# A change to a kernel

A Trainium2 kernel in raw Bass for eight cores. Each change is traced through the code before it is run; then its result is given, and at the end why.

## The inputs

From the reference program:

~~~python
kernel_name = 'mk_adj_resnorm_d2_adj_256_ad6de9'
~~~

The reference program's inputs, by name, type and shape, before any split over the cores:

~~~text
x: float32 [16, 1024, 256]
adj: float32 [16, 1024, 1024]
L0_gnn_W1: float32 [5, 256, 512]
L0_gnn_b1: float32 [5, 512]
L0_gnn_W2: float32 [5, 512, 256]
L0_gnn_b2: float32 [5, 256]
L0_gnn_fusion_w: float32 [5]
L1_gnn_w_se: float32 [3, 256]
L1_gnn_b_se: float32 [3]
L1_gnn_conv1_w: float32 [256, 256, 1]
L1_gnn_bn1_g: float32 [256]
L1_gnn_bn1_b: float32 [256]
L1_gnn_bn1_m: float32 [256]
L1_gnn_bn1_v: float32 [256]
L1_gnn_conv2_w: float32 [256, 256, 17]
L1_gnn_bn2_g: float32 [256]
L1_gnn_bn2_b: float32 [256]
L1_gnn_bn2_m: float32 [256]
L1_gnn_bn2_v: float32 [256]
L1_gnn_w_msg: float32 [256, 256]
L1_gnn_b_msg: float32 [256]
L1_gnn_w_ih: float32 [768, 512]
L1_gnn_b_ih: float32 [768]
L1_gnn_w_hh: float32 [768, 256]
L1_gnn_b_hh: float32 [768]
~~~

## The kernel

This version passes the check below. Parts that the changes do not touch are left out, as marked.

~~~python
from contextlib import ExitStack
import numpy as np
import concourse.bass as bass
from concourse import mybir
P = 128
NCORES = 8
NB, N, D = 16, 1024, 256
B = NB // NCORES
DC = D // P
NT = N // P
H2 = N // 2
DH = 512
HC = DH // P
GROUPS = [list(range(25)), [0, 1, 2, 3, 4, 5, 6, 7, 8], [0, 9, 10, 11, 12, 13, 14],
          [6, 7, 8, 12, 13, 14], [3, 4, 5, 9, 10, 11]]
NG = len(GROUPS)
GN = 25
GP = 32
# ... lines 19 to 24 stand in the diff
W3 = 3 * D
# ... lines 26 to 31 left out
AX = mybir.AxisListType.X
# ... lines 33 to 37 left out
    def sem(self, name):
        return self.ctx.enter_context(self.nc.semaphore(f"{self.tag}_{name}"))
class Region:
    def __init__(self, nc, start, size):
        self.nc, self.end, self.limit = nc, start, start + size
    def sb(self, name, shape, dt=F32):
        at = self.end
        self.end += -(-4 * int(np.prod(shape[1:])) // 32) * 32
        assert self.end <= self.limit, (name, self.end - self.limit)
        return self.nc.alloc_sbuf_tensor_at(name, shape, dt, offset=at)
class Shared:
    pass
def products(nc, out, pairs, start=True, stop=True):
    last = None
    steps = [(a, b) for ah, al, bh, bl in pairs for a, b in ((ah, bh), (ah, bl), (al, bh))]
    for k, (a, b) in enumerate(steps):
        last = nc.tensor.matmul(out, a, b, start=start and k == 0, stop=stop and k == len(steps) - 1)
    return last
def whole_program(nc, t):
    with ExitStack() as ctx:
        m = Space(nc, ctx, "f")
        TAP_BYTES = 4 * DC * NPAIR * D
        STREAM_BYTES = 4 * 2 * DC * 2 * PQ
        SLOTS = 3
        at = [-(-nc.sbuf_base // 32) * 32]
        def region(size):
            at[0] += size
            return Region(nc, at[0] - size, size)
        f = Shared()
        x_place = region(2 * 4 * B * DC * N)
# ... lines 68 to 80 stand in the diff
        wlo = taps_place.sb("wlo", [P, 2, DC * 3, D], F32R)
        f.h = region(4 * 2 * DC * 4 * HQ)
        h4 = Region(nc, f.h.end, 4 * 2 * DC * 4 * HQ).sb("h4", [P, 2 * DC, 4, HQ])
# ... lines 84 to 92 left out
        sums_place = Region(nc, f.sums.end, 2 * 4 * DC * 2 * H2)
        M0 = sums_place.sb("M0", [P, DC, 2, H2])
        Y0 = sums_place.sb("Y0", [P, DC, 2, H2])
# ... lines 96 to 121 stand in the diff
        w1lo = w1_place.sb("w1lo", [P, DC, D], F32R)
# ... lines 123 to 127 left out
        ident = f.spare.sb("ident", [P, P])
        bn = f.spare.sb("bn", [P, 2, 4, DC])
        bnp = f.spare.sb("bnp", [P, 2, DC])
        scale = f.spare.sb("scale", [P, 2, DC])
        shift = f.spare.sb("shift", [P, 2, DC])
        minus_scale = f.spare.sb("minus_scale", [P, DC])
        half = f.half = f.spare.sb("half", [P, B * NT])
# ... lines 135 to 164 stand in the diff
        bag = m.sem("mean_var_done")
        fadd = m.sem("fused_added")
# ... lines 167 to 170 left out
        xhr = m.sem("x1T_hi_ready")
        xlr = m.sem("x1T_lo_ready")
        cw = m.sem("conv1_weights_split")
        c1 = m.sem("conv1_multiplied")
        hr = m.sem("h_ready")
# ... lines 176 to 199 left out
        START = {j: [(0, 0), (1, 1), (0, 3)] for j in (0, 1, 2)} | {3: [(1, 0), (0, 2), (1, 3)]}
        LAST_USE = [max(n for n, sm in enumerate(SUMS) if sm[2] == k) for k in range(ND)]
        OPS = [(n, odd, co) for n, sm in enumerate(SUMS) if n > 1 for odd in ADDS[sm[1]] for co in range(DC)]
# ... lines 203 to 209 stand in the diff
                 ((0, 1), range(0, 1), 16)]
        NU = len(UNITS)
        X1_STORES = 16 * sum(len(u[0]) for u in UNITS)
        def span(e):
            bs, ks, _n = UNITS[e]
            return slice(bs[0], bs[-1] + 1), slice(ks[0] * P, (ks[-1] + 1) * P)
        def part_of(bank, e):
# ... lines 217 to 236 stand in the diff
        f.taps_split, f.multiplied, f.streams, f.y_added, f.y_summed, f.Y_SUMS = wo, c2, dr, ya, sr, OPS_TO[NS - 1]
        nodes_sync, nodes_gpsimd, nodes_scalar, nodes_vector, nodes_tensor = nodes_stage(nc, t, m, f)
        with nc.Block() as block:
# ... lines 240 to 264 stand in the diff
                    sp.wait_ge(x1r, ready)
                    for b in bs:
                        at = slice(ks[0], ks[-1] + 1)
                        sp.dma_start(t["x1"][b][:, at, :], x1[:, b, at, :]).then_inc(x_st, 16)
                sp.wait_ge(x_st, X1_STORES)
                nodes_late()
            @block.gpsimd
# ... lines 272 to 278 stand in the diff
                def rstd_of(ph):
                    bs, ks = PHASES[ph]
                    at = (slice(None), slice(bs[0], bs[-1] + 1), slice(ks[0], ks[-1] + 1))
                    pool.wait_ge(vep, 2 * ph + 2)
                    h = half[:, 0:len(bs) * len(ks)].rearrange("p (b k) -> p b k", b=len(bs))
                    nc.gpsimd.tensor_tensor(rstd[at], veps[at], h, ALU.pow).then_inc(rst, 1)
                    pool.wait_ge(rst, 2 * ph + 1)
                    nc.gpsimd.tensor_tensor(offset[at], negmean[at], rstd[at], ALU.mult).then_inc(rst, 1)
                def sum_taps(a):
                    c = PS[a]
                    pool.wait_ge(wo, 4 * a + 1)
                    pool.dma_start(taps(c, 0), taps(c, 1), accum_op=ALU.add).then_inc(ts, 16)
# ... lines 291 to 303 stand in the diff
                    for b in range(B):
                        pool.wait_ge(yb, B * co + b + 1)
                        pool.dma_start(y[:, co, b, :], xlo[:, b, co, :].bitcast(F32), accum_op=ALU.add).then_inc(yi, 16)
# ... lines 307 to 310 left out
            def _(act):
# ... lines 312 to 325 left out
                def scale_x(ph):
                    act.wait_ge(rst, 2 * ph + 2)
                    for b, k in PHASE_TILES[ph]:
                        nc.scalar.activation(x1[:, b, k, :], x1[:, b, k, :], ACT.Identity, scale=rstd[:, b, k:k + 1],
                                             bias=offset[:, b, k:k + 1]).then_inc(x1r, 1)
                def high_x(e):
# ... lines 332 to 338 stand in the diff
                    for c in range(DC):
# ... lines 340 to 353 stand in the diff
                        ins = nc.scalar.activation(hT[:, k, e, :], bank[:, e * GR:(e + 1) * GR], ACT.Relu,
# ... lines 355 to 368 stand in the diff
                        if k == 0 and i == 0:
# ... lines 370 to 381 left out
                def begin_y(co, b):
                    if co == b == 0:
                        act.wait_ge(wo, 4)
                    nc.scalar.activation(y[:, co, b, :], xhi[:, b, co, :].bitcast(F32), ACT.Identity,
                                         bias=shift[:, 1, co:co + 1]).then_inc(yb, 1)
                (nodes_early, bias_s, hi_rows, exps, hi_msg, hi_A, weights_high, first_gate_weights,
# ... lines 388 to 421 stand in the diff
                for k in range(1, SLOTS):
# ... lines 423 to 453 left out
            def _(v):
# ... lines 455 to 457 left out
                def link(ins):
                    links[0] += 1
                    ins.then_inc(dve, 1)
                    v.wait_ge(dve, links[0])
                def norm(ph):
                    bs, ks = PHASES[ph]
                    at = (slice(None), slice(bs[0], bs[-1] + 1), slice(ks[0], ks[-1] + 1))
                    for b, k in PHASE_TILES[ph]:
                        nc.vector.bn_stats(stats[:, b, k, :], x1[:, b, k, :]).then_inc(bst, 1)
                    v.wait_ge(bst, TILES_TO[ph])
                    nc.vector.memset(mark[:, :], 0.0)
                    for b, k in PHASE_TILES[ph]:
                        nc.vector.bn_aggr(mv[:, b, k, :], stats[:, b, k, :]).then_inc(bag, 1)
                    v.wait_ge(bag, TILES_TO[ph])
                    nc.vector.tensor_scalar(veps[at], mv[at + (1,)], EPS, None, ALU.add).then_inc(vep, 1)
                    nc.vector.tensor_scalar(negmean[at], mv[at + (0,)], -1.0, None, ALU.mult).then_inc(vep, 1)
                def bn_coefficients():
# ... lines 475 to 479 left out
                    nc.vector.tensor_tensor(shift[:, :, :], bn[:, :, 2, :], scale[:, :, :], ALU.mult).then_inc(chain, 1)
                    v.wait_ge(chain, 3)
                    nc.vector.tensor_tensor(shift[:, :, :], bn[:, :, 1, :], shift[:, :, :], ALU.subtract).then_inc(chain, 1)
                    nc.vector.tensor_scalar(minus_scale[:, :], scale[:, 1, :], -1.0, None, ALU.mult).then_inc(chain, 1)
                def low_x(e):
# ... lines 485 to 506 stand in the diff
                    if a == 0:
                        v.wait_ge(gs, 1)
                    v.wait_ge(wo, 4 * a + 1)
                    nc.vector.tensor_tensor(taps(c, 0), taps(c, 0), taps(c, 2), ALU.add).then_inc(outer_r, 1)
# ... lines 511 to 538 left out
                def stream(k):
# ... lines 540 to 560 left out
                    elif j == 0:
                        nc.vector.tensor_tensor(to[:, :, :, lo], S[:, :, :, lo], S[:, :, :, hi], ALU.subtract).then_inc(dr, 1)
                    elif j == 1:
                        nc.vector.tensor_tensor(to[:, :, 0, lo], S[:, :, 1, lo], S[:, :, 0, hi], ALU.add)
                        nc.vector.tensor_tensor(to[:, :, 1, lo], S[:, :, 0, hi], S[:, :, 1, hi], ALU.add).then_inc(dr, 1)
                    else:
# ... lines 567 to 573 stand in the diff
                        v.wait_ge(mr0, 2 * DC)
# ... lines 575 to 577 left out
                    for odd, co in [(odd, co) for odd in ADDS[j] for co in range(DC)][ops]:
                        at = OPS.index((n, odd, co))
                        v.wait_ge(c2, DC * n + co + 1)
                        if at > 1:
                            v.wait_ge(sr, at - 1)
                        minus = j == 3 or (j == 2 and odd)
                        bank = pY[2 * (n % 2) + co][:, :]
# ... lines 585 to 591 stand in the diff
                        so_far = M0 if c == 0 and j in (0, 3) else to
                        nc.vector.tensor_tensor(to[:, co, odd, :], so_far[:, co, odd, :], bank,
                                                ALU.subtract if minus else ALU.add).then_inc(sr, 1)
                def add_up(p, co):
                    v.wait_ge(yi, 16 * B * DC)
                    v.wait_ge(sr, OPS_TO[7 if p == 0 else 3])
# ... lines 598 to 609 stand in the diff
                link(nc.vector.tensor_reduce(deg[:, :], A[:], axis=AX, op=ALU.add))
# ... lines 611 to 663 stand in the diff
                taps_low(1)
# ... lines 665 to 708 left out
            def _(pe):
                def transposes(e):
# ... lines 711 to 722 stand in the diff
                    bs, cols = span(e)
# ... lines 724 to 742 stand in the diff
                    fill = FILLS.index((step, k))
                    if fill >= 4:
                        await_read(*FILLS[fill - 4])
                def transpose_adj(k):
                    pe.wait_ge(il, 16)
                    pe.wait_ge(an, 1)
# ... lines 749 to 768 stand in the diff
                    await_read("H", k)
                    bank_free("S", k)
                    for e in range(HC):
                        ins = nc.tensor.matmul(bank_of("S", k)[0:GR, 0:D], hT[:, k, e, :], w2[k][:, e, :],
# ... lines 773 to 784 stand in the diff
# ... lines 785 to 789 left out
                    for ci in range(DC):
# ... lines 791 to 795 left out
                        for co in range(DC):
                            steps = []
                            for L in range(3):
# ... lines 799 to 803 left out
                                steps.append((whi[:, n % 2, 3 * ci + L, cs], wlo[:, n % 2, 3 * ci + L, cs], cols[0], cols[1]))
                            ins = products(nc, pY[2 * (n % 2) + co][:, :].rearrange("p (b w) -> p b w", b=B), steps,
# ... lines 806 to 826 stand in the diff
# ... lines 827 to 837 left out
def nodes_stage(nc, t, m, f):
    SR = 12
    LR = 16
    XK = 2 * DC
    xhi, xlo, y, half = f.xhi, f.xlo, f.y, f.half
# ... lines 843 to 849 left out
    rows = f.spare.sb("rows", [LR, 6])
# ... lines 851 to 867 left out
    adj = f.odd.sb("adj", [P, 4, H2])
    E = f.odd.sb("E", [P, 4, H2])
    x1 = f.odd.sb("n_x1", [P, 2, D])
# ... lines 871 to 889 left out
    ld = m.sem("n_constants_loaded")
# ... lines 891 to 894 left out
    bs = m.sem("n_biases_summed_by_dma")
# ... lines 896 to 945 left out
    NW, NM = len(WTS), 1 + DC
    wl = [m.sem(f"n_weights_staged{n}") for n in range(NW)]
# ... lines 948 to 1271 left out
        def norm(g_b, g_k):
            g = 8 * g_b + g_k
            v.wait_ge(g_p, g + 1)
            if not (first(g_b) and g_k < 2):
                v.wait_ge(o_st[g_k % 2], 64 * g_b + 16 * (g_k // 2))
            nc.vector.tensor_scalar(outt[:, g_k % 2, :], res[:, :], mv[:, 0:1], rstd[:, :],
                                    ALU.subtract, ALU.mult).then_inc(o_r, 1)
# ... lines 1279 to 1331 left out
    def tensor(pe):
# ... lines 1333 to 1436 left out
        def late():
            for b in range(B):
                body(b)
            for k in range(4, NT):
                gate_rz(B - 1, k)
# ... lines 1442 to 1448 stand in the diff
    t["x1"] = nc.dram_tensor("x1_scratch", (B, P, NT, D), F32, kind="Internal").ap()
    whole_program(nc, t)
# ... lines 1451 to 1463 stand in the diff
    rows = np.zeros((16, 6), np.float32)
    rows[0:6, 0] = 1
    rows[6:12, 1] = 1
    rows[12:14, 2] = 1
    rows[14, 0] = rows[15, 1] = 1
    rows[[0, 1, 2, 6, 7, 8], 3] = 2
    rows[[3, 4, 5, 9, 10, 11], 4] = 2
    rows[12, 3] = rows[13, 4] = 1
# ... lines 1472 to 1474 left out
def layout(i, c):
    def parts(w):
        return np.ascontiguousarray(w.reshape(-1, P, w.shape[-1]).transpose(1, 0, 2))
# ... lines 1478 to 1483 stand in the diff
    for q in range(B):
        l0_adj[q, :GN, q, :GN] = adj[q, :GN, :GN]
    bn = np.stack([np.stack([i[f"L1_gnn_bn{k}_{f}"].reshape(DC, P) for f in "gbmv"]) for k in (1, 2)])
# ... lines 1487 to 1503 stand in the diff
        "b_ih": rep(i["L1_gnn_b_ih"]), "b_hh": rep(i["L1_gnn_b_hh"]), "b_msg": rep(i["L1_gnn_b_msg"]),
    }
def kernel(**inputs):
# ... lines 1507 to 1510 left out
    for core in range(NCORES):
# ... lines 1512 to 1516 left out
    t = {k: nc.dram_tensor(f"in_{k}", in_maps[0][f"in_{k}"].shape, F32, kind="ExternalInput").ap() for k in INPUTS}
    t["out"] = nc.dram_tensor("out", (B, P, NT, D), F32, kind="ExternalOutput").ap()
# ... lines 1519 to 1522 stand in the diff
~~~

## The check

Each version is built for the chip and then run in the instruction-level simulator with its race detector on. The run must end, and the outputs must be finite and agree with the reference within bounds. A version can fail by a data race, a semaphore race, a deadlock, NaN or inf, wrong values, a read of memory that it has not written, or a refusal by the build. The simulator fills memory that was never written with NaN and refuses most reads of bytes that still belong to an earlier tile. The race detector takes semaphore waits and drains, with what follows from them, as order. Queue order serves between TensorE's matmuls and transposes, except in the row-tile case below; on another engine it does not order a compute instruction's write after an earlier compute instruction's read, whatever the distance. It also counts as data races, when nothing orders them, two engines on one PSUM bank and 32-partition quadrant, reads included; two matmuls from different row tiles of one tiling mode into one bank and quadrant; and two Pool instructions in which different Q7 cores both read or both write the same 16 partitions, the cores being counted from each operand's start partition. A wait on an engine's compute instruction covers its earlier compute instructions. Most reads of SBUF or PSUM bytes last written under another tensor's name are refused, padding included.

## Change 1, to the kernel above

~~~diff
--- before.py
+++ after.py
@@ -19,6 +19,8 @@
 GR = B * GP
 TAPS, PAD = 17, 8
 NPAIR = (TAPS + 1) // 2
+NL = DC * 3
+WR = P // 4
 PQ = (N + 2 * PAD) // 4
 HQ = PQ + 2
 EPS = 1e-5
@@ -68,13 +70,12 @@
         xhi = f.xhi = x_place.sb("xhi", [P, B, DC, N], F32R)
         xlo = f.xlo = x_place.sb("xlo", [P, B, DC, N], F32R)
         pair_place = region(TAP_BYTES)
-        pairs = Region(nc, pair_place.end, TAP_BYTES).sb("pairs", [P, DC, NPAIR, D])
+        pairs = Region(nc, pair_place.end, TAP_BYTES).sb("pairs", [P, 3, NL, D])
         y = f.y = Region(nc, pair_place.end, TAP_BYTES).sb("y", [P, DC, B, N])
         f.ylo = pair_place.sb("ylo", [P, DC, B, N], F32R)
-        w2_place = Region(nc, pair_place.end - 4 * DC * B * N, TAP_BYTES)
         f.even, f.odd = region(TAP_BYTES), region(TAP_BYTES)
-        even = Region(nc, f.even.end, TAP_BYTES).sb("even", [P, DC, NPAIR, D])
-        odd = Region(nc, f.odd.end, TAP_BYTES).sb("odd", [P, DC, NPAIR, D])
+        even = Region(nc, f.even.end, TAP_BYTES).sb("even", [P, 3, NL, D])
+        odd = Region(nc, f.odd.end, TAP_BYTES).sb("odd", [P, 3, NL, D])
         f.taps = region(4 * 4 * DC * 3 * D)
         taps_place = Region(nc, f.taps.end, 4 * 4 * DC * 3 * D)
         whi = taps_place.sb("whi", [P, 2, DC * 3, D], F32R)
@@ -96,26 +97,25 @@
         g = Region(nc, early_at, f.sums.end - early_at)
         x1 = Region(nc, f.sums.end, 4 * B * NT * D).sb("x1", [P, B, NT, D])
         w1 = g.sb("w1", [P, NG, DC, DH])
-        w2 = [(g if k == 0 else w2_place).sb(f"w2_{k}", [P, HC, D])[:, :, :] for k in range(NG)]
-        x0T = g.sb("x0T", [P, DC, GR])
-        small = g.sb("small", [GR, 2 * NG * GR + GR + 2 * NG])
+        w2 = [g.sb(f"w2_{k}", [P, HC, D])[:, :, :] for k in range(NG)]
+        x0 = g.sb("x0", [GR, D])
+        small = g.sb("small", [GR, 2 * NG * GR + GR])
         gmask, geye = [small[:, k * NG * GR:(k + 1) * NG * GR].rearrange("p (g n) -> p g n", g=NG) for k in range(2)]
-        adj0, member, fw = [small[:, 2 * NG * GR + a:2 * NG * GR + b] for a, b in (
-            (0, GR), (GR, GR + NG), (GR + NG, GR + 2 * NG))]
+        adj0 = small[:, 2 * NG * GR:2 * NG * GR + GR]
+        fw_all = g.sb("fw", [P, NG])
+        fw = fw_all[:, :]
         b1 = g.sb("b1", [P, NG, HC])
-        b2 = g.sb("b2", [GP, NG, D])
         A = g.sb("A", [GR, NG, GR])
-        nadjT = g.sb("nadjT", [GR, NG, GR])
+        nadjT = g.sb("nadjT", [GR + 1, NG, GR])
+        zT = g.sb("zT", [P, DC, NG * GR])
         deg, deg0, dsafe, dpow, dhave, dinv, ghalf = [g.sb(n, [GR, NG]) for n in (
             "deg", "deg0", "dsafe", "dpow", "dhave", "dinv", "ghalf")]
-        wmax, wsum, wrec = [g.sb(n, [GR, 1]) for n in ("wmax", "wsum", "wrec")]
-        wexp, wsm, wmem = [g.sb(n, [GR, NG]) for n in ("wexp", "wsm", "wmem")]
-        sup1 = g.sb("sup1", [GR, NG, DH])
+        wmax, wsum, wrec = [g.sb(n, [P, 1]) for n in ("wmax", "wsum", "wrec")]
+        wexp, wsm = [g.sb(n, [P, NG]) for n in ("wexp", "wsm")]
         hT = Region(nc, f.taps.end + 3 * 4 * DC * 3 * D, 4 * DC * 3 * D).sb("hT", [P, NG, HC, GR])
-        sup2 = Region(nc, f.taps.end + 2 * 4 * DC * 3 * D, 4 * DC * 3 * D).sb("sup2", [GR, NG, D])
-        pre = g.sb("pre", [GP, 2, B, D])
-        act2 = g.sb("act2", [GP, 2, B, D])
-        fused = g.sb("fused", [GP, B, D])
+        sup2 = Region(nc, f.taps.end + 2 * 4 * DC * 3 * D, 4 * DC * 3 * D).sb("sup2", [GR + 1, NG, D])
+        act2 = g.sb("act2", [P, 2, DC * GR])
+        fusedT = g.sb("fusedT", [P, DC, B, P])
         w1_place = Region(nc, f.taps.end + 4 * DC * 3 * D, 4 * DC * 3 * D)
         w1stage = w1_place.sb("w1stage", [P, DC, D])
         w1hi = w1_place.sb("w1hi", [P, DC, D], F32R)
@@ -135,30 +135,32 @@
         pY = [m.bank(f"pY{k}") for k in range(4)]
         pT = [m.bank(f"pT{k}") for k in range(2)]
         pH = [m.bank(f"pH{k}") for k in range(2)]
-        ld = m.sem("x0T_loaded")
+        ld = m.sem("x0_loaded")
         gl = m.sem("group_constants_loaded")
         il = m.sem("ident_loaded")
-        x_ld = [m.sem(f"x_loaded{k}") for k in range(4)]
+        x_ld = [m.sem(f"x_loaded{k}") for k in range(5)]
         cl = m.sem("conv_constants_loaded")
         w1l = [m.sem(f"w1_loaded{k}") for k in range(NG)]
         w2l = [m.sem(f"w2_loaded{k}") for k in range(NG)]
         b1l = m.sem("b1_loaded")
-        b2l = m.sem("b2_loaded")
-        wl = m.sem("taps_loaded")
+        b2l = m.sem("group_rows_loaded")
+        wl = [m.sem(f"taps_loaded{k}") for k in range(3)]
         x_st = m.sem("x1_stored")
         hset = m.sem("half_set")
         pads = m.sem("pads_zeroed")
+        fz = m.sem("fused_zeroed")
         dve = m.sem("dve_chain")
         pw = m.sem("degree_powered")
         an = m.sem("adj_rows_normed")
         tr = m.sem("adj_transposed")
         nt = m.sem("nadjT_ready")
         wm = m.sem("fusion_max")
+        sm = m.sem("fusion_weights_ready")
         we = m.sem("fusion_exp")
         gm = m.sem("group_multiplied")
         gr = m.sem("group_bank_read")
         om = m.sem("group_out_multiplied")
-        orr = m.sem("group_out_read")
+        fm = m.sem("group_fused_transposed")
         ar = m.sem("group_out_weighted")
         fr_g = m.sem("group_fused")
         bst = m.sem("bn_stats_done")
@@ -203,7 +205,8 @@
         OPS_TO = [sum(o[0] <= n for o in OPS) for n in range(NS)]
         STREAM_AT = {LAST_USE[k - SLOTS] + 1: k for k in range(SLOTS, ND)}
         DW = PQ - 1
-        PHASES = [((0,), range(4, 8)), ((1,), range(4, 8)), ((0, 1), range(1, 4)), ((0, 1), range(0, 1))]
+        PHASES = [((0,), range(4, 8)), ((1,), range(4, 8)), ((0,), range(1, 4)), ((1,), range(1, 4)), ((0, 1), range(0, 1))]
+        NPH = len(PHASES)
         PHASE_TILES = [[(b, k) for b in bs for k in ks] for bs, ks in PHASES]
         TILES_TO = [sum(len(p) for p in PHASE_TILES[:n + 1]) for n in range(len(PHASES))]
         UNITS = [((0,), range(4, 8), 4), ((1,), range(4, 8), 8), ((0,), range(1, 4), 11), ((1,), range(1, 4), 14),
@@ -217,20 +220,18 @@
             bs, ks, _n = UNITS[e]
             return bank[:, 0:len(bs) * len(ks) * P].rearrange("p (b w) -> p b w", b=len(bs))
         def taps(c, i):
-            if c == 1:
-                return pairs[:].rearrange("p c k n -> p (c k) n")[:, i::3, :]
-            return (even, odd)[c // 2][:].rearrange("p c k n -> p (c k) n")[:, i::3, :]
+            return {0: even, 1: pairs, 2: odd}[c][:, i]
         def tap_source(n):
             c, j, _k = SUMS[n]
             return taps(c, {0: 0, 3: 2, 1: 2 if n < 4 else 0, 2: 1}[j]), j in (1, 2)
-        FILLS = [(w[0], int(w[1])) for w in "U0 U1 T0 U2 U3 U4 H0 H1 S0 H2 S1 O0 H3 S2 O1 H4 S3 O2 S4 O3 O4".split()]
-        ACT_FILLS = [w for w in FILLS if w[0] in "UHS"]
+        FILLS = [(w[0], int(w[1])) for w in "T0 Z0 Z1 H0 H1 H2 H3 H4 S0 S1 O0 S2 O1 S3 O2 S4 O3 O4 F0".split()]
+        ACT_FILLS = [w for w in FILLS if w[0] in "ZHS"]
         def bank_of(step, k):
             return pY[FILLS.index((step, k)) % 4]
-        def x_bank(e, ci):
-            return pY[ci] if e in (2, 4) else pT[ci]
-        def h_bank(e, c):
-            return pY[2 + c] if e % 2 else pH[c]
+        def by_node(x):
+            return x.rearrange("p (q w r) -> p q w r", q=DC * B, r=4)
+        def by_place():
+            return fusedT[:].rearrange("p c b (r w) -> p (c b) w r", r=4)[:, :, 0:GP // 4, :]
         def all_groups(x):
             return x[:, :].unsqueeze(2).to_broadcast([GR, NG, GR])
         f.NS, f.ND, f.pY, f.pT, f.pH = NS, ND, pY, pT, pH
@@ -240,25 +241,29 @@
             @block.sync
             def _(sp):
                 def load_x(e):
-                    q, nh = e % 2, 1 - e // 2
-                    sp.dma_start(x1[:, q, 4 * nh:4 * nh + 4, :], t["x"][q][:, 4 * nh:4 * nh + 4, :]).then_inc(x_ld[e], 16)
-                sp.dma_start(x0T[:], t["l0_xT"]).then_inc(ld, 16)
+                    bs, ks = PHASES[e]
+                    bs, ks = slice(bs[0], bs[-1] + 1), slice(ks[0], ks[-1] + 1)
+                    sp.dma_start(x1[:, bs, ks, :], t["x"][:, bs, ks, :]).then_inc(x_ld[e], 16)
+                def load_w2(k):
+                    sp.dma_start(w2[k], t["l0_w2"][:, k]).then_inc(w2l[k], 16)
+                sp.dma_start(small[:], t["l0_small"]).then_inc(gl, 16)
+                sp.dma_start(x0[:], t["l0_x"]).then_inc(ld, 16)
                 for k in range(NG):
                     sp.dma_start(w1[:, k], t["l0_w1"][:, k]).then_inc(w1l[k], 16)
-                    if k == 0:
-                        sp.dma_start(small[:], t["l0_small"]).then_inc(gl, 16)
                 load_x(0)
                 sp.dma_start(w1stage[:], t["conv1_w"]).then_inc(cl, 16)
                 sp.dma_start(bn[:], t["bn"]).then_inc(cl, 16)
-                for k in range(NG):
-                    sp.dma_start(w2[k], t["l0_w2"][:, k]).then_inc(w2l[k], 16)
-                    if k == 0:
-                        sp.dma_start(b2[:], t["l0_b2"]).then_inc(b2l, 16)
-                for e in range(1, 4):
-                    load_x(e)
-                for i in range(DC):
-                    sp.dma_start(even[:, i, :, :], t["conv2_w"][:, i, 0::2, :]).then_inc(wl, 16)
-                    sp.dma_start(odd[:, i, 0:TAPS // 2, :], t["conv2_w"][:, i, 1::2, :]).then_inc(wl, 16)
+                load_x(1)
+                for k in range(3):
+                    load_w2(k)
+                load_x(2)
+                load_w2(3)
+                load_x(4)
+                load_x(3)
+                load_w2(4)
+                for i in (0, 2, 1):
+                    sp.dma_start(even[:, i], t["conv2_w"][:, 0, i]).then_inc(wl[i], 16)
+                    sp.dma_start(odd[:, i], t["conv2_w"][:, 1, i]).then_inc(wl[i], 16)
                 nodes_early, nodes_late = nodes_sync(sp)
                 nodes_early()
                 for bs, ks, ready in UNITS:
@@ -272,7 +277,7 @@
             def _(pool):
                 nc.gpsimd.memset(ghalf[:, :], -0.5).then_inc(hset, 1)
                 nc.gpsimd.memset(half[:, :], -0.5).then_inc(hset, 1)
-                nc.gpsimd.memset(odd[:, :, NPAIR - 1, :], 0.0).then_inc(pads, 1)
+                nc.gpsimd.memset(fusedT[:], 0.0).then_inc(fz, 1)
                 nc.gpsimd.memset(h4[:, :, :, 0:PAD // 4], 0.0).then_inc(pads, 1)
                 nc.gpsimd.memset(h4[:, :, :, (PAD + N) // 4:HQ], 0.0).then_inc(pads, 1)
                 pool.wait_ge(hset, 2)
@@ -291,13 +296,13 @@
                     pool.wait_ge(ts, 32 * a - 16)
                     pool.dma_start(taps(c, 0), taps(c, 2), accum_op=ALU.add).then_inc(ts, 16)
                 nodes_early, nodes_late = nodes_gpsimd(pool)
-                pool.wait_ge(dve, 5)
+                pool.wait_ge(dve, 6)
                 nc.gpsimd.tensor_tensor(dpow[:, :], dsafe[:, :], ghalf[:, :], ALU.pow).then_inc(pw, 1)
                 rstd_of(0)
                 pool.wait_ge(chain, 1)
                 nc.gpsimd.tensor_tensor(bnp[:].rearrange("p a c -> p (a c)"), scale[:].rearrange("p a c -> p (a c)"),
                                         half[:, 0:2 * DC], ALU.pow).then_inc(pows, 1)
-                for ph in range(1, 4):
+                for ph in range(1, NPH):
                     rstd_of(ph)
                 sum_taps(1)
                 for co in range(DC):
@@ -332,7 +337,7 @@
                     bs, cols = span(e)
                     for ci in range(DC):
                         act.wait_ge(xt, DC * e + ci + 1)
-                        nc.scalar.copy(xhi[:, bs, ci, cols], part_of(x_bank(e, ci), e)).then_inc(xhr, 1)
+                        nc.scalar.copy(xhi[:, bs, ci, cols], part_of(pT[ci], e)).then_inc(xhr, 1)
                 def relu_h(e):
                     bs, cols = span(e)
                     at = slice((PAD + cols.start) // 4, (PAD + cols.stop) // 4)
@@ -340,14 +345,15 @@
                         if e == 0:
                             act.wait_ge(chain, 4)
                         act.wait_ge(c1, DC * e + c + 1)
-                        nc.scalar.activation(h4[:, 2 * c + bs.start:2 * c + bs.stop, :, at],
-                                             part_of(h_bank(e, c), e).rearrange("p b (w r) -> p b r w", r=4), ACT.Relu,
-                                             scale=scale[:, 0, c:c + 1], bias=shift[:, 0, c:c + 1]).then_inc(hr, 1)
+                        nc.scalar.activation(
+                            h4[:, 2 * c + bs.start:2 * c + bs.stop, :, at].rearrange("p b r (k w) -> p b r k w", w=WR),
+                            part_of(pH[c], e).rearrange("p b (k r w) -> p b r k w", r=4, w=WR), ACT.Relu,
+                            scale=scale[:, 0, c:c + 1], bias=shift[:, 0, c:c + 1]).then_inc(hr, 1)
                 def await_fill(step, k):
                     act.wait_ge(gm, ACT_FILLS.index((step, k)) + 1)
                     return bank_of(step, k)
-                def read_sup1(k):
-                    nc.scalar.copy(sup1[:, k, :], await_fill("U", k)[0:GR, :]).then_inc(gr, 1)
+                def read_z(c):
+                    nc.scalar.copy(zT[:, c, :], await_fill("Z", c)[:, 0:NG * GR]).then_inc(gr, 1)
                 def relu_group(k):
                     bank = await_fill("H", k)
                     for e in range(HC):
@@ -355,14 +361,16 @@
                                                    bias=b1[:, k, e:e + 1])
                     ins.then_inc(gr, 1)
                 def read_sup2(k):
-                    nc.scalar.copy(sup2[:, k, :], await_fill("S", k)[0:GR, 0:D]).then_inc(gr, 1)
-                read_group = {"U": read_sup1, "H": relu_group, "S": read_sup2}
+                    nc.scalar.copy(sup2[0:GR, k, :], await_fill("S", k)[0:GR, 0:D]).then_inc(gr, 1)
                 def weight_out(k):
-                    act.wait_ge(orr, k + 1)
+                    act.wait_ge(om, k + 1)
+                    if k == 0:
+                        act.wait_ge(fz, 1)
                     if k >= 3:
-                        act.wait_ge(fr_g, k - 1)
-                    out = fused if k == 0 else act2[:, k % 2]
-                    nc.scalar.activation(out[:, :, :], pre[:, k % 2], ACT.Relu, scale=wmem[0:GP, k:k + 1]).then_inc(ar, 1)
+                        act.wait_ge(fr_g, k - 2)
+                    out = by_place() if k == 0 else by_node(act2[:, k % 2])
+                    nc.scalar.activation(out, by_node(bank_of("O", k)[:, 0:DC * GR]), ACT.Relu,
+                                         scale=wsm[:, k:k + 1]).then_inc(ar, 1)
                 def high_d(k):
                     a = k % SLOTS
                     for i in range(DC):
@@ -388,34 +396,43 @@
                  nodes_late) = nodes_scalar(act)
                 act.dma_start(ident[:], t["ident"]).then_inc(il, 16)
                 act.dma_start(b1[:], t["l0_b1"]).then_inc(b1l, 16)
+                act.dma_start(fw_all[:], t["l0_fw"]).then_inc(b1l, 16)
+                act.dma_start(nadjT[GR:GR + 1], t["l0_member"]).then_inc(b2l, 16)
+                act.dma_start(sup2[GR:GR + 1], t["l0_b2"]).then_inc(b2l, 16)
                 act.wait_ge(wm, 1)
                 nc.scalar.activation(wexp[:, :], fw, ACT.Exp, bias=wmax[:, :], accum_out=wsum[:, :]).then_inc(we, 1)
-                act.wait_ge(b1l, 16)
-                for step, k in ACT_FILLS:
-                    read_group[step](k)
-                    if step == "S" and k >= 2:
-                        weight_out(k - 2)
-                    if (step, k) == ("U", 4):
-                        act.wait_ge(cl, 32)
-                        nc.scalar.copy(w1hi[:], w1stage[:]).then_inc(cw, 1)
-                    if (step, k) == ("H", 0):
-                        scale_x(0)
-                    if (step, k) == ("H", 4):
-                        scale_x(1)
-                    if (step, k) == ("S", 3):
-                        high_x(0)
+                act.wait_ge(b1l, 32)
+                for c in range(DC):
+                    read_z(c)
+                for k in range(NG):
+                    relu_group(k)
+                act.wait_ge(cl, 32)
+                nc.scalar.copy(w1hi[:], w1stage[:]).then_inc(cw, 1)
+                scale_x(0)
+                read_sup2(0)
+                high_x(0)
+                scale_x(1)
+                read_sup2(1)
+                act.wait_ge(sm, 1)
+                weight_out(0)
+                relu_h(0)
+                read_sup2(2)
+                weight_out(1)
                 high_x(1)
+                read_sup2(3)
+                weight_out(2)
+                scale_x(2)
+                relu_h(1)
+                high_x(2)
+                read_sup2(4)
                 weight_out(3)
                 weight_out(4)
-                scale_x(2)
-                relu_h(0)
-                high_x(2)
                 scale_x(3)
+                relu_h(2)
                 high_x(3)
-                relu_h(1)
+                scale_x(4)
+                relu_h(3)
                 high_x(4)
-                relu_h(2)
-                relu_h(3)
                 relu_h(4)
                 high_d(0)
                 taps_high(1)
@@ -485,22 +502,15 @@
                     bs, cols = span(e)
                     for ci in range(DC):
                         v.wait_ge(xhr, DC * e + ci + 1)
-                        nc.vector.tensor_tensor(xlo[:, bs, ci, cols], part_of(x_bank(e, ci), e), xhi[:, bs, ci, cols].bitcast(F32),
+                        nc.vector.tensor_tensor(xlo[:, bs, ci, cols], part_of(pT[ci], e), xhi[:, bs, ci, cols].bitcast(F32),
                                                 ALU.subtract).then_inc(xlr, 1)
-                def bias_out(k):
-                    v.wait_ge(om, k + 1)
-                    if k >= 2:
-                        v.wait_ge(ar, k - 1)
-                    nc.vector.tensor_tensor(pre[:, k % 2], bank_of("O", k)[0:GP, :].rearrange("p (b d) -> p b d", b=B),
-                                            b2[:, k, :].unsqueeze(1).to_broadcast([GP, B, D]), ALU.add).then_inc(orr, 1)
                 def add_out(k):
-                    if k == 0:
-                        return
                     v.wait_ge(ar, k + 1)
                     if k > 1:
                         v.wait_ge(fr_g, k - 1)
-                    nc.vector.tensor_tensor(fused[:, :, :], fused[:, :, :], act2[:, k % 2], ALU.add).then_inc(fr_g, 1)
+                    nc.vector.tensor_tensor(by_place(), by_place(), by_node(act2[:, k % 2]), ALU.add).then_inc(fr_g, 1)
                 def sum_pairs(i):
+                    v.wait_ge(wl[i], 32)
                     nc.vector.tensor_tensor(taps(1, i), taps(0, i), taps(2, i), ALU.add).then_inc(gs, 1)
                 def outer_taps(a):
                     c = PS[a]
@@ -567,7 +577,9 @@
                         nc.vector.tensor_tensor(to[:, :, 0, lo], S[:, :, 0, hi], S[:, :, 1, lo], ALU.subtract)
                         nc.vector.tensor_tensor(to[:, :, 1, lo], S[:, :, 1, hi], S[:, :, 0, hi], ALU.subtract).then_inc(dr, 1)
                 def y_part(co, p, odd):
-                    return y[:, co, :, :].rearrange("p b (w r) -> p b w r", r=4)[:, :, :, 2 * odd + p]
+                    return y[:, co, :, :].rearrange("p b (k r w) -> p (b k) r w", r=4, w=WR)[:, :, 2 * odd + p, :]
+                def by_tile(x):
+                    return x.rearrange("p (q w) -> p q w", w=WR)
                 def sums(n, ops=slice(None)):
                     c, j, _k = SUMS[n]
                     if n == 2:
@@ -585,7 +597,7 @@
                         if c == 2:
                             view = y_part(co, 1, odd)
                             nc.vector.scalar_tensor_tensor(
-                                view, bank.rearrange("p (b w) -> p b w", b=B),
+                                view, by_tile(bank),
                                 minus_scale[:, co:co + 1] if minus else scale[:, 1, co:co + 1], view,
                                 ALU.mult, ALU.add).then_inc(sr, 1)
                             continue
@@ -598,12 +610,15 @@
                     for odd in range(2):
                         view = y_part(co, p, odd)
                         ins = nc.vector.scalar_tensor_tensor(
-                            view, (Y0, M0)[p][:, co, odd, :].rearrange("p (b w) -> p b w", b=B), scale[:, 1, co:co + 1], view,
+                            view, by_tile((Y0, M0)[p][:, co, odd, :]), scale[:, 1, co:co + 1], view,
                             ALU.mult, ALU.add)
                     ins.then_inc(ya, 1)
                 def last_sums(n):
                     if n < 4:
                         sums(NS - 1, slice(n, n + 1))
+                v.wait_ge(b1l, 32)
+                link(nc.vector.tensor_reduce(wrec[:, :], fw, axis=AX, op=ALU.max))
+                nc.vector.tensor_scalar(wmax[:, :], wrec[:, :], -1.0, None, ALU.mult).then_inc(wm, 1)
                 v.wait_ge(gl, 16)
                 link(nc.vector.tensor_tensor(A[:], adj0.unsqueeze(1).to_broadcast([GR, NG, GR]), gmask, ALU.mult))
                 link(nc.vector.tensor_tensor(A[:], A[:], geye, ALU.add))
@@ -611,53 +626,47 @@
                 link(nc.vector.tensor_scalar(deg0[:, :], deg[:, :], 0.0, None, ALU.is_equal))
                 link(nc.vector.tensor_tensor(dsafe[:, :], deg[:, :], deg0[:, :], ALU.add))
                 link(nc.vector.tensor_scalar(dhave[:, :], deg0[:, :], -1.0, 1.0, ALU.mult, ALU.add))
-                link(nc.vector.tensor_reduce(wrec[:, :], fw, axis=AX, op=ALU.max))
-                nc.vector.tensor_scalar(wmax[:, :], wrec[:, :], -1.0, None, ALU.mult).then_inc(wm, 1)
                 v.wait_ge(pw, 1)
                 link(nc.vector.tensor_tensor(dinv[:, :], dpow[:, :], dhave[:, :], ALU.mult))
                 nc.vector.tensor_tensor(A[:], A[:], all_groups(dinv), ALU.mult).then_inc(an, 1)
                 v.wait_ge(tr, 1)
-                nc.vector.tensor_tensor(nadjT[:], bank_of("T", 0)[0:GR, 0:NG * GR].rearrange("p (g n) -> p g n", g=NG),
+                nc.vector.tensor_tensor(nadjT[0:GR], bank_of("T", 0)[0:GR, 0:NG * GR].rearrange("p (g n) -> p g n", g=NG),
                                         all_groups(dinv), ALU.mult).then_inc(nt, 1)
                 v.wait_ge(we, 1)
                 link(nc.vector.reciprocal(wrec[:, :], wsum[:, :]))
-                link(nc.vector.tensor_scalar(wsm[:, :], wexp[:, :], wrec[:, :], None, ALU.mult))
-                link(nc.vector.tensor_tensor(wmem[:, :], wsm[:, :], member, ALU.mult))
+                nc.vector.tensor_scalar(wsm[:, :], wexp[:, :], wrec[:, :], None, ALU.mult).then_inc(sm, 1)
                 v.wait_ge(x_ld[0], 16)
                 norm(0)
                 bn_coefficients()
                 v.wait_ge(cw, 1)
                 nc.vector.tensor_tensor(w1lo[:], w1stage[:], w1hi[:].bitcast(F32), ALU.subtract).then_inc(cw, 1)
-                v.wait_ge(b2l, 16)
-                for k in range(NG):
-                    bias_out(k)
-                    if k:
-                        add_out(k - 1)
-                    if k == 0:
-                        v.wait_ge(x_ld[1], 16)
-                        norm(1)
-                    if k == 1:
-                        for e in (2, 3):
-                            v.wait_ge(x_ld[e], 16)
-                        norm(2)
-                    if k == 2:
-                        low_x(0)
+                v.wait_ge(x_ld[1], 16)
+                norm(1)
+                low_x(0)
+                v.wait_ge(x_ld[2], 16)
+                norm(2)
+                add_out(1)
                 low_x(1)
-                add_out(NG - 1)
-                v.wait_ge(fr_g, NG - 1)
-                nc.vector.tensor_tensor(x1[0:GN, :, 0, :], x1[0:GN, :, 0, :], fused[0:GN], ALU.add).then_inc(fadd, 1)
+                add_out(2)
+                v.wait_ge(x_ld[3], 16)
+                norm(3)
+                low_x(2)
+                add_out(3)
+                add_out(4)
+                v.wait_ge(fm, 1)
+                v.wait_ge(x_ld[4], 16)
+                nc.vector.tensor_tensor(x1[:, :, 0, :], x1[:, :, 0, :], bank_of("F", 0)[:, :].rearrange("p (b d) -> p b d", b=B),
+                                        ALU.add).then_inc(fadd, 1)
                 v.wait_ge(fadd, 1)
-                norm(3)
-                v.wait_ge(wl, 32 * DC)
-                v.wait_ge(gm, len(ACT_FILLS))
+                norm(4)
+                low_x(3)
+                v.wait_ge(wl[0], 32)
                 nc.vector.tensor_tensor(taps(1, 0), taps(0, 0), taps(2, 0), ALU.add).then_inc(gs0, 1)
-                low_x(2)
-                low_x(3)
                 v.wait_ge(gs0, 1)
                 nc.vector.tensor_copy(whi[:, 0], tap_source(0)[0]).then_inc(wh, 1)
                 low_x(4)
                 taps_low(0)
-                v.wait_ge(pads, 3)
+                v.wait_ge(pads, 2)
                 stream(0)
                 sum_pairs(2)
                 v.wait_ge(gs, 1)
@@ -711,12 +720,10 @@
                     bs, ks, ready = UNITS[e]
                     pe.wait_ge(x1r, ready)
                     for ci in range(DC):
-                        if e == 2:
-                            pe.wait_ge(orr, NG)
-                        elif e:
-                            pe.wait_ge(xlr, DC * max(0, e - 2) + ci + 1)
+                        if e:
+                            pe.wait_ge(xlr, DC * (e - 1) + ci + 1)
                         for at, (b, k) in enumerate((b, k) for b in bs for k in ks):
-                            ins = nc.tensor.transpose(x_bank(e, ci)[:, at * P:(at + 1) * P],
+                            ins = nc.tensor.transpose(pT[ci][:, at * P:(at + 1) * P],
                                                       x1[:, b, k, ci * P:(ci + 1) * P], ident[:, :])
                         ins.then_inc(xt, 1)
                 def conv1(e):
@@ -724,19 +731,17 @@
                     pe.wait_ge(cw, 2)
                     pe.wait_ge(xlr, DC * e + DC)
                     for c in range(DC):
-                        if e == 1:
-                            pe.wait_ge(orr, NG)
-                        if e > 1:
-                            pe.wait_ge(hr, DC * (e - 2) + c + 1)
+                        if e:
+                            pe.wait_ge(hr, DC * (e - 1) + c + 1)
                         cs = slice(c * P, (c + 1) * P)
-                        products(nc, part_of(h_bank(e, c), e), [
+                        products(nc, part_of(pH[c], e), [
                             (w1hi[:, i, cs], w1lo[:, i, cs], xhi[:, bs, i, cols], xlo[:, bs, i, cols])
                             for i in range(DC)]).then_inc(c1, 1)
                 def await_read(step, k):
                     if step == "T":
                         pe.wait_ge(nt, 1)
                     elif step == "O":
-                        pe.wait_ge(orr, k + 1)
+                        pe.wait_ge(ar, k + 1)
                     else:
                         pe.wait_ge(gr, ACT_FILLS.index((step, k)) + 1)
                 def bank_free(step, k):
@@ -749,20 +754,21 @@
                     for k in range(NG):
                         ins = nc.tensor.transpose(bank_of("T", 0)[0:GR, k * GR:(k + 1) * GR], A[:, k, :], ident[0:GR, 0:GR])
                     ins.then_inc(tr, 1)
-                def project(k):
+                def aggregate(c):
+                    pe.wait_ge(ld, 16)
+                    pe.wait_ge(nt, 1)
+                    bank_free("Z", c)
+                    nc.tensor.matmul(bank_of("Z", c)[:, 0:NG * GR], x0[:, c * P:(c + 1) * P],
+                                     nadjT[0:GR].rearrange("p g n -> p (g n)"), start=True, stop=True).then_inc(gm, 1)
+                def hidden(k):
                     pe.wait_ge(w1l[k], 16)
-                    bank_free("U", k)
-                    for c in range(DC):
-                        ins = nc.tensor.matmul(bank_of("U", k)[0:GR, :], x0T[:, c, :], w1[:, k, c, :],
-                                               start=c == 0, stop=c == DC - 1)
-                    ins.then_inc(gm, 1)
-                def hidden(k):
-                    pe.wait_ge(nt, 1)
-                    await_read("U", k)
+                    if k == 0:
+                        await_read("Z", DC - 1)
                     bank_free("H", k)
                     for e in range(HC):
-                        ins = nc.tensor.matmul(bank_of("H", k)[:, e * GR:(e + 1) * GR], sup1[:, k, e * P:(e + 1) * P],
-                                               nadjT[:, k, :], start=True, stop=True)
+                        for c in range(DC):
+                            ins = nc.tensor.matmul(bank_of("H", k)[:, e * GR:(e + 1) * GR], w1[:, k, c, e * P:(e + 1) * P],
+                                                   zT[:, c, k * GR:(k + 1) * GR], start=c == 0, stop=c == DC - 1)
                     ins.then_inc(gm, 1)
                 def support(k):
                     pe.wait_ge(w2l[k], 16)
@@ -773,12 +779,22 @@
                                                start=e == 0, stop=e == HC - 1)
                     ins.then_inc(gm, 1)
                 def group_out(k):
+                    if k == 0:
+                        pe.wait_ge(b2l, 32)
                     await_read("S", k)
                     bank_free("O", k)
+                    for c in range(DC):
+                        ins = nc.tensor.matmul(bank_of("O", k)[:, c * GR:(c + 1) * GR], sup2[:, k, c * P:(c + 1) * P],
+                                               nadjT[:, k, :], start=True, stop=True)
+                    ins.then_inc(om, 1)
+                def fuse(k):
+                    pe.wait_ge(fr_g, NG - 1)
+                    bank_free("F", k)
                     for b in range(B):
-                        ins = nc.tensor.matmul(bank_of("O", k)[0:GP, b * D:(b + 1) * D], nadjT[:, k, b * GP:(b + 1) * GP],
-                                               sup2[:, k, :], start=True, stop=True)
-                    ins.then_inc(om, 1)
+                        for c in range(DC):
+                            ins = nc.tensor.transpose(bank_of("F", k)[:, b * D + c * P:b * D + (c + 1) * P],
+                                                      fusedT[:, c, b, :], ident[:, :])
+                    ins.then_inc(fm, 1)
                 def conv2(n):
                     c, j, k = SUMS[n]
                     a = k % SLOTS
@@ -806,21 +822,31 @@
                                            start=ci == 0, stop=ci == DC - 1)
                             if ci == DC - 1:
                                 ins.then_inc(c2, 1)
-                pe.wait_ge(ld, 16)
-                fill = {"U": project, "T": transpose_adj, "H": hidden, "S": support, "O": group_out}
-                for step, k in FILLS:
-                    fill[step](k)
-                    if (step, k) == ("H", 4):
-                        transposes(0)
-                    if (step, k) == ("O", 3):
-                        transposes(1)
+                transpose_adj(0)
+                for c in range(DC):
+                    aggregate(c)
+                for k in range(NG):
+                    hidden(k)
+                support(0)
+                transposes(0)
+                support(1)
+                group_out(0)
                 conv1(0)
+                support(2)
+                group_out(1)
+                transposes(1)
+                support(3)
+                group_out(2)
                 conv1(1)
                 transposes(2)
+                support(4)
+                group_out(3)
+                group_out(4)
+                fuse(0)
+                conv1(2)
                 transposes(3)
-                conv1(2)
+                conv1(3)
                 transposes(4)
-                conv1(3)
                 conv1(4)
                 multiply_s, multiply_rows, dist, multiply_msg, nodes_late = nodes_tensor(pe)
                 for n in range(NS):
@@ -1442,7 +1468,7 @@
                 gate_n(B - 1, k)
         return multiply_s, multiply_rows, dist, multiply_msg, late
     return sync, gpsimd, scalar, vector, tensor
-INPUTS = ["x", "adjT", "l0_xT", "l0_small", "ident", "l0_w1", "l0_b1",
+INPUTS = ["x", "adjT", "l0_x", "l0_fw", "l0_member", "l0_small", "ident", "l0_w1", "l0_b1",
           "l0_w2", "l0_b2", "conv1_w", "conv2_w", "bn", "w_ih", "w_hh", "w_msg", "w_se", "b_se", "sel",
           "rows", "b_ih", "b_hh", "b_msg"]
 def build(nc, t):
@@ -1451,13 +1477,13 @@
 def constants():
     gmask = np.zeros((GR, NG, GR), np.float32)
     geye = np.zeros((GR, NG, GR), np.float32)
-    member = np.zeros((GR, NG), np.float32)
+    member = np.zeros((1, NG, GR), np.float32)
     for g, idx in enumerate(GROUPS):
         for q in range(B):
             rows = GP * q + np.array(idx)
             gmask[np.ix_(rows, [g], rows)] = 1
             geye[rows, g, rows] = 1
-            member[rows, g] = 1
+            member[0, g, rows] = 1
     sel = np.zeros((SK, P), np.float32)
     sel[np.arange(12), np.arange(12)] = 1
     sel[SQ:SQ + 3, 12:16] = -1
@@ -1478,6 +1504,8 @@
     def rep(v, rows=P):
         return np.ascontiguousarray(np.broadcast_to(v, (rows,) + v.shape))
     x, adj = i["x"], i["adj"]
+    taps = np.zeros((D, 2 * NPAIR, D), np.float32)
+    taps[:, :TAPS] = i["L1_gnn_conv2_w"].transpose(1, 2, 0)
     l0_x = np.zeros((B, GP, D), np.float32)
     l0_x[:, :GN] = x[:, :GN]
     l0_adj = np.zeros((B, GP, B, GP), np.float32)
@@ -1487,17 +1515,17 @@
     w_se = np.concatenate([i["L1_gnn_w_se"].T] * 4, axis=1)
     b_se = np.concatenate([i["L1_gnn_b_se"]] * 4)
     return {
-        "x": np.ascontiguousarray(x.reshape(B, NT, P, D).transpose(0, 2, 1, 3)),
-        "adjT": np.ascontiguousarray(adj.transpose(0, 2, 1).reshape(B, NT, P, N).transpose(0, 2, 1, 3)),
-        "l0_xT": np.ascontiguousarray(l0_x.reshape(GR, DC, P).transpose(2, 1, 0)),
-        "l0_small": np.concatenate([c["l0_gmask"].reshape(GR, -1), c["l0_geye"].reshape(GR, -1), l0_adj.reshape(GR, GR),
-                                    c["l0_member"], rep(i["L0_gnn_fusion_w"], GR)], axis=1),
+        "x": np.ascontiguousarray(x.reshape(B, NT, WR, 4, D).transpose(3, 2, 0, 1, 4).reshape(P, B, NT, D)),
+        "adjT": np.ascontiguousarray(adj.reshape(B, NT, WR, 4, NT, WR, 4).transpose(0, 6, 5, 4, 1, 3, 2).reshape(B, P, NT, N)),
+        "l0_x": l0_x.reshape(GR, D),
+        "l0_fw": rep(i["L0_gnn_fusion_w"]),
+        "l0_small": np.concatenate([c["l0_gmask"].reshape(GR, -1), c["l0_geye"].reshape(GR, -1), l0_adj.reshape(GR, GR)], axis=1),
         "l0_w1": np.ascontiguousarray(i["L0_gnn_W1"].reshape(NG, DC, P, DH).transpose(2, 0, 1, 3)),
         "l0_w2": np.ascontiguousarray(i["L0_gnn_W2"].reshape(NG, HC, P, D).transpose(2, 0, 1, 3)),
         "l0_b1": np.ascontiguousarray(i["L0_gnn_b1"].reshape(NG, HC, P).transpose(2, 0, 1)),
-        "l0_b2": rep(i["L0_gnn_b2"], GP),
+        "l0_b2": i["L0_gnn_b2"].reshape(1, NG, D),
         "conv1_w": parts(i["L1_gnn_conv1_w"][:, :, 0].T),
-        "conv2_w": np.ascontiguousarray(i["L1_gnn_conv2_w"].transpose(1, 2, 0).reshape(DC, P, TAPS, D).transpose(1, 0, 2, 3)),
+        "conv2_w": np.ascontiguousarray(taps.reshape(DC, P, 3, 3, 2, D).transpose(1, 4, 3, 0, 2, 5).reshape(P, 2, 3, NL, D)),
         "bn": np.ascontiguousarray(bn.transpose(3, 0, 1, 2)),
         "w_ih": parts(i["L1_gnn_w_ih"].T), "w_hh": parts(i["L1_gnn_w_hh"].T), "w_msg": parts(i["L1_gnn_w_msg"].T),
         "w_se": parts(w_se), "b_se": b_se.reshape(-1, 1),
@@ -1519,4 +1547,4 @@
     build(nc, t)
     r = run_bass_kernel_spmd(nc, in_maps, core_ids=list(range(NCORES)))
     out = np.concatenate([r.results[core]["out"] for core in range(NCORES)])
-    return np.ascontiguousarray(out.transpose(0, 2, 1, 3).reshape(NB, N, D))
+    return np.ascontiguousarray(out.reshape(NB, 4, WR, NT, D).transpose(0, 3, 2, 1, 4).reshape(NB, N, D))
~~~

### Trace

1. The diff, hunk by hunk.
 - Constants: `NL = DC*3 = 6`, `WR = 32`.
 - Tap tensors become `[P, 3, NL, D]`, and `w2_place` goes.
 - Region `g`: all `w2`, plus `x0`, `zT`, `fusedT` and a 65-row `nadjT`. `sup2` (taps place) gains a row. `sup1`, `pre`, `b2`, `wmem` go.
 - Semaphores: `x_ld` 5, `wl` 3, new `fz`, `sm`, `fm`; `orr` goes.
 - `PHASES` 5; new `FILLS`; conv1 uses only pT/pH.
 - SP loads reordered; Pool zeroes `fusedT`; dve wait 5→6.
 - ACT, DVE and PE orders rewritten.
 - `y_part`, `relu_h` and the host layouts use a permuted node order.

2. Space in `g`, bytes per partition.
 - New: w1 20480, w2 20480, x0 1024, small 2816, fw 32, b1 96, A 1280, nadjT 1280, zT 2560, seven degree tiles 224, softmax 160, act2 1024, fusedT 2048. Sum 53504.
 - Old: 20480+4096+512+2880+96+5120+1280+1280+224+192+10240+4096+4096+2048 = 56640.
 - It shrinks inside the same bounds. The tap tensors keep 18432 bytes.

3. Fill banks, index mod 4: T0:0, Z0:1, Z1:2, H0:3, H1:0, H2:1, H3:2, H4:3, S0:0, S1:1, O0:2, S2:3, O1:0, S3:1, O2:2, S4:3, O3:0, O4:1, F0:2. PE issues in this order.
 - H1 waits `nt`; H2 and H3 wait for the Z reads; H4 waits for H0's.
 - O2 waits for O0's read, ar≥1. O3 waits ar≥2. F0 waits for O2, ar≥3.
 - `gm` and `gr` count Z0, Z1, H0-4, S0-4 in that order on both engines, 12 in all.

4. Can the three new orders lock?
 - PE's S0, transposes(0), S1, O0, conv1(0) need x1r≥4 (scale_x(0)) and xlr≥2 (low_x(0) after norm(1)). ACT reaches `high_x(0)` before it needs O0.
 - ACT's `relu_h(0)` needs conv1(0), which stands before S2 on PE; ACT reads S2 afterwards.
 - PE's O2 needs the S2 read and ar≥1. conv1(1) needs low_x(1), behind `add_out(1)` on DVE: ar≥2, so om≥2, and O1 is issued earlier.
 - transposes(2) needs x1r≥11 = 4+4+3, from scale_x(2) after norm(2), ahead of add_out(1) on DVE. ACT puts scale_x(2) before relu_h(1).
 - O4 needs the S4 read. PE issues S4 after transposes(2), and ACT reads it after high_x(2).
 - weight_out(4) needs om≥5 and fr_g≥2; add_out(2) has run. add_out(3) and (4) take fr_g to 4, F0 passes, and DVE's `fm` wait is met.
 - conv1(2) needs low_x(2), before add_out(3), and relu_h(1). x1r≥14 and 16 follow from phases 3 and 4. conv1(3) needs low_x(3), after norm(4), whose input is F0, already issued. There is no cycle.

5. Pool's `pool.wait_ge(dve, 6)`: links are wrec 1, A 2, A 3, deg 4, deg0 5, dsafe 6. The value covers `dsafe`, and each link waits for itself.

6. Fusion buffers.
 - `act2[:, 1]` is used by k=1 and 3: k=3 waits fr_g≥1, add_out(1). `act2[:, 0]` by 2 and 4: k=4 waits fr_g≥2, add_out(2). Both reads are covered.
 - k=0 writes `fusedT` after `fz`. The memset wrote all of it, so the full-width transposes in `fuse` read no unwritten bytes; fr_g≥4 carries ar and fz with it.

7. Softmax.
 - `fw` now comes by ACT-issued DMA; `b1l` totals 32, and DVE and ACT wait for 32.
 - `wrec` is overwritten by the reciprocal after the `wmax` instruction read it. wm → ACT → we → `v.wait_ge(we, 1)` orders that.
 - `wsm` reaches ACT through `sm`.

8. The bias row: who writes partition 64 of `nadjT` and `sup2`?
 - Two DMAs on `b2l`; `pe.wait_ge(b2l, 32)` stands at k=0, the full total. Rows 0-63 come from DVE and ACT.
 - K=65 is within 128 rows, with output [128, 64] per c.
 - Value: relu(w·(sup·adj + b2·member)) with w>0 equals w·relu. For non-members the adjacency column and member are zero, so the result is 0, matching the old `wmem` factor.

9. Aggregation first: `x0` [64,128] as stationary, `nadjT[0:GR]` [64,320] as moving, giving [128,320] fp32 = 1280 bytes in one bank. `hidden` multiplies w1 by `zT`, two steps per e. A start for the next e clears bits, not data, so finished columns keep their values, as the Trainium skill's PSUM page says.

10. Permutation.
 - Host x: partition r·32+w holds node 128k+4w+r. adjT's transpose (0,6,5,4,1,3,2) gives (rj,wj,tile j,tile i,ri,wi), the same map on both sides. The output reshape inverts it.
 - `by_node` splits node = 4w+r, and `by_place` puts it at r·32+w with w<8, covering 32 nodes. F0 gives column b·256+c·128, matching x1.
 - `relu_h` sends (k r w) to h4[r, (k w)]. A four-free-dim view might be too deep: but b=1 in units 0-3 and k=1 in unit 4, so three dims vary; the operand layout named in the skill's SBUF page is 4-D.
 - `y_part` yields [P,16,32]: b step 1024 = 8·128 merges, and bank column b·256+32k+w matches `by_tile`.

11. Taps. Tap 6L+2i+parity is pair 3L+i, and the NL index is 3·ci+L, as before with `i::3`. The 18th tap is host zero, so the removed odd memset and pads 3→2 agree. DVE waits `wl[0]` before pair 0 and `wl[i]` in `sum_pairs`. The ACT tap waits are left out.

12. The removed `gm` wait guarded w2 under `pairs`. w2 is now in `g`. DVE passes `fm` before writing `pairs`, `whi` or streams, and PE's earlier H, S and O reads precede F0. `w1lo` sits under whi slot 1, not slot 0.

13. Earlier h4 writes: does h4 overlap `g`? The Pool pad memsets at each row's ends run from the start with no wait on `g`'s users, so an overlap would already have clashed. Unit columns start at 2 and end at 258, clear of the pads.

14. pT/pH reuse. transposes(e) waits xlr≥2(e−1)+ci+1; low_x also follows high_x. conv1(e) waits hr≥2(e−1)+c+1. F0's pY2 is read by DVE before it produces conv2's operands. The nodes stage's first use of pT is left out; pT's last reader is now low_x(4) instead of low_x(3).

15. x1 tile 0: DVE waits `x_ld[4]` and `fm`, adds SBUF and PSUM (one PSUM input), waits `fadd`, then norm(4). Semaphores grow by five; the total cannot be formed.

16. No fault was found in the printed lines. The riskiest new access is the full-width read of `fusedT` and its F0 bank, closed by `pe.wait_ge(fr_g, NG - 1)` and `v.wait_ge(fm, 1)`. What remains is unseen: the first waits of the nodes stage on pT and the ACT tap waits. A pass is expected.

Verdict before the run: it passes the check (chance of passing: 82 in 100).

### Result

The version passed the check. It also gave the right result on a Trainium2 chip.

## Why change 1 passed

A near version failed with a data race:

~~~text
RaceCondition: Single-core race (core 0)
READ(dsafe_81) without proper synchronization with prior op WRITE(dsafe_81) which is DVE instruction #7, but this READ is only synchronized with DVE instructions through #6.
Prior Instruction I-1056 : DVE TensorTensor wait:S[f_dve_chain]>=5 out=[dt.float32@dsafe_81_set:[[5, 64], [1, 5]]] in=[dt.float32@deg_79_set:[[5, 64], [1, 5]], dt.float32@deg0_80_set:[[5, 64], [1, 5]]] op=AluOpType.add  update:S[f_dve_chain]++1
[cut]
~~~

From that version to this one:

~~~diff
--- before.py
+++ after.py
@@ -297,5 +297,5 @@
                     pool.dma_start(taps(c, 0), taps(c, 2), accum_op=ALU.add).then_inc(ts, 16)
                 nodes_early, nodes_late = nodes_gpsimd(pool)
-                pool.wait_ge(dve, 5)
+                pool.wait_ge(dve, 6)
                 nc.gpsimd.tensor_tensor(dpow[:, :], dsafe[:, :], ghalf[:, :], ALU.pow).then_inc(pw, 1)
                 rstd_of(0)
@@ -1548,3 +1548,3 @@
     r = run_bass_kernel_spmd(nc, in_maps, core_ids=list(range(NCORES)))
     out = np.concatenate([r.results[core]["out"] for core in range(NCORES)])
-    return np.ascontiguousarray(out.transpose(0, 2, 1, 3).reshape(NB, N, D))
+    return np.ascontiguousarray(out.reshape(NB, 4, WR, NT, D).transpose(0, 3, 2, 1, 4).reshape(NB, N, D))
~~~

The change moves the fusion-weight reduction to the head of DVE's chain: `link(nc.vector.tensor_reduce(wrec[:, :], fw, ...))` now precedes the first `A` product. The links from the first `A` product to `dhave` each move up by one; `dinv` and what follows keep their numbers. The counts are `wrec` 1, `A` 2, `A` 3, `deg` 4, `deg0` 5, `dsafe` 6. The unlinked `wmax` lies between them, so `dsafe` is DVE instruction #7.

Pool reads `dsafe` in the `dpow` instruction, and only `pool.wait_ge(dve, 6)` orders that read. Before the change the reduction came after `dhave`, `dsafe` was link 5, and a wait for 5 was exact.

The near version kept 5. Its message matches: I-1056 waits for `f_dve_chain` at 5, then adds one, and the read is "only synchronized with DVE instructions through #6", which is `deg0`. The rule comes from the checker and the message: a cross-engine read needs a wait whose value covers the write. On a chip Pool could likewise read `dsafe` before the add lands.

The near version also returned the output without undoing the node permutation. That fault was never reached; its effect is not run.

Other risks close in the printed code: `fz` and `fr_g` before `fuse`, `b2l` at 32 before the 65-row matmul, and `ar` before an O bank is refilled.

The trace in hindsight. The forecast was right. Step 5 decided it: it recounted the links and put `dsafe` at 6, the line the near version lacks. The byte sums of 53504 and 56640, the bank list, the 12 `gm` counts and the five extra semaphores all recount correctly. Step 13 rested on a guess: where `g` starts is left out, and it inferred disjointness from the unordered pad memsets. Steps 11, 14 and 15 left the ACT tap waits, the nodes stage's first use of pT and the semaphore total open. The pass settles these for the checker and the build, and the chip run gave the right result.

To carry over. When an instruction that increments a chained semaphore is moved ahead of others, recount the chain and compare every fixed wait value on other engines with the new position of the write it must cover.
